# A change to a kernel

A Trainium2 kernel in raw Bass. Each change is traced through the code before it is run; then its result is given, and at the end why.

## The inputs

From the reference program:

~~~python
kernel_name = 'mk_xattn_ffn_d4_seqx_r8_d59ff1'
~~~

The reference program's inputs, by name, type and shape:

~~~text
x: float32 [4, 256, 128]
ctx_1024: float32 [4, 64, 128]
fside_SxS2_0: float32 [256, 64]
mask_BxS_bf1: bool [4, 256]
L0_xattn_Wq: float32 [128, 128]
L0_xattn_Wk: float32 [128, 128]
L0_xattn_Wv: float32 [128, 128]
L0_xattn_Wo: float32 [128, 128]
L0_ffn_Wr: float32 [128, 8]
L0_ffn_W1: float32 [8, 128, 512]
L0_ffn_W2: float32 [8, 512, 128]
L1_xattn_fm_w: float32 [8, 8]
L1_xattn_fm_b: float32 [8]
L1_xattn_fc_w: float32 [128, 256]
L1_xattn_fc_b: float32 [128]
L1_ffn_gate_w: float32 [16, 128]
L1_ffn_Wg: float32 [16, 512, 128]
L1_ffn_Wu: float32 [16, 512, 128]
L1_ffn_Wd: float32 [16, 128, 512]
L1_ffn_Sg: float32 [256, 128]
L1_ffn_Su: float32 [256, 128]
L1_ffn_Sd: float32 [128, 256]
L2_xattn_W_q: float32 [128, 128]
L2_xattn_W_k: float32 [128, 128]
L2_xattn_W_v: float32 [128, 128]
L2_xattn_W_o: float32 [128, 128]
L2_ffn_Wr: float32 [128, 16]
L2_ffn_Wg: float32 [16, 128, 64]
L2_ffn_Wu: float32 [16, 128, 64]
L2_ffn_Wd: float32 [16, 64, 128]
L2_ffn_Sg: float32 [128, 128]
L2_ffn_Su: float32 [128, 128]
L2_ffn_Sd: float32 [128, 128]
L3_xattn_Wq: float32 [16, 128, 64]
L3_xattn_Wk: float32 [16, 128, 64]
L3_xattn_Wv: float32 [16, 128, 64]
L3_xattn_Wo: float32 [1024, 128]
L3_ffn_router_w: float32 [8, 128]
L3_ffn_gate_w: float32 [8, 352, 128]
L3_ffn_up_w: float32 [8, 352, 128]
L3_ffn_down_w: float32 [8, 128, 352]
~~~

## The kernel

This version passes the check below. Parts that the changes do not touch are left out, as marked.

~~~python
import math
from contextlib import ExitStack
import concourse.bass as bass
from concourse import mybir
ALU = mybir.AluOpType
ACT = mybir.ActivationFunctionType
AX = mybir.AxisListType
F32 = mybir.dt.float32
BF16 = mybir.dt.bfloat16
I32 = mybir.dt.int32
U8 = mybir.dt.uint8
P = 128
D = 128
TOK = 1024
T = TOK // P
# ... lines 16 to 36 left out
def build(nc, x_in, ctxT, fside, qmask, aw0, aw1, fmT, fmb, fcb, aw2, aw3,
          wr0, wr1, wr2, wr3, fw0, fw1, fw2, fw3, sh1, sh2, out):
    with ExitStack() as ctx:
# ... lines 40 to 42 left out
        def S(name):
            if name not in sems:
                sems[name] = ctx.enter_context(nc.semaphore(name.replace(" ", "_")))
            return sems[name]
        bank = [ctx.enter_context(nc.psum_tensor(f"bank{i}", [P, 512], F32)) for i in range(8)]
# ... lines 48 to 67 left out
        zero_bf = sb("zero_bf", [P, 512], BF16)
# ... lines 69 to 237 left out
        def _(sp):
            x_t = x_in.rearrange("(t p) d -> p t d", p=P)
            sp.dma_start(x[:, 0:4, :], x_t[:, 0:4, :]).then_inc(S("x_in"), 16)
# ... lines 241 to 280 left out
            for p in range(2):
                sp.wait_ge(S(f"sent{p}"), 2 * 5 * 16)
# ... lines 283 to 302 left out
            for p in range(2):
                sp.wait_ge(S(f"sent{p}"), 160 + 8 * 16)
            xd_odd_t = xd_odd.rearrange("(t p) d -> p t d", p=P)
            for h, landed in enumerate(("x_in", "x_back")):
# ... lines 307 to 318 left out
            sp.wait_ge(S("rows_out"), 16 * T)
# ... lines 320 to 324 left out
        def _(pool):
# ... lines 326 to 340 left out
            def later_constants():
# ... lines 342 to 352 left out
                chain(pool.memset(zero_bf[:, :], 0.0))
# ... lines 354 to 431 left out
            def experts0():
# ... lines 433 to 439 left out
                def scatter(p, k):
                    pool.wait_ge(S("eo"), 5 * p + k + 1)
                    pool.indirect_dma_start(yd, bass.IndirectOffsetOnAxis(to_row[:, 5 * p + k:5 * p + k + 1], 0),
                                            eo0[:, 5 * (p % 2) + k, :], None, bounds_check=2 * TOK - 1, oob_is_err=False
                                            ).then_inc(S(f"sent{p % 2}"), 16)
# ... lines 445 to 450 left out
            def experts1():
# ... lines 452 to 456 left out
                def scatter_add(e):
                    pool.wait_ge(S("eo"), 20 + e + 1)
                    if e >= 2:
                        pool.wait_ge(S(f"sent{e % 2}"), 160 + 16 * (e // 2))
                    pool.indirect_dma_start(xd_odd if e % 2 else xd, bass.IndirectOffsetOnAxis(idx[:, e:e + 1], 0), eo[:, e % 3, :], None,
                                            compute_op=ALU.add).then_inc(S(f"sent{e % 2}"), 16)
# ... lines 463 to 506 left out
            for t in range(T):
                pool.indirect_dma_start(sdram, bass.IndirectOffsetOnAxis(pos[:, t:t + 1], 0), rows[:, t, :], None
                                        ).then_inc(S("rows_out"), 16)
# ... lines 510 to 514 left out
        def _(pe):
# ... lines 516 to 530 left out
                    pe.transpose(bank[2][:, 0:D], aw2_sb[:, 0, :], ident[:, :]).then_inc(S("wqT_mm"), 1)
                    for b in range(B):
                        mm = pe.matmul(bank[1][:, b * D:(b + 1) * D], ctx_dup[:, b].rearrange("p s k -> p (s k)"), aw2_sb[:, 2, :],
                                       start=True, stop=True)
                    mm.then_inc(S("vproj"), 1)
                elif layer == 0:
                    pe.wait_ge(S("aw0_in"), 32)
                    pe.matmul(bank[0][:, 0:BK], aw0_sb[:, 1, :], ctx_sb[:, :], start=True, stop=True).then_inc(S("proj"), 1)
                    keys0(0)
                    pe.wait_ge(S("ctx_in"), 48)
                    for b in range(B):
                        mm = pe.matmul(bank[3][:, b * D:(b + 1) * D], ctx_dup[:, b].rearrange("p s k -> p (s k)"), aw0_sb[:, 2, :],
                                       start=True, stop=True)
                    mm.then_inc(S("vproj"), 1)
                elif layer == 1:
                    pe.wait_ge(S("fm2"), 1)
                    for c in range(2):
                        pe.matmul(bank[c][:, 0:BK], fm2[:, c].rearrange("p h s e -> p (h s e)"), ctx_sb[:, :],
                                  start=True, stop=True).then_inc(S("proj"), 1)
                    for b in range(B):
                        pe.matmul(bank[2 + b][:, 0:256], ctx_dup[:, b].rearrange("p s k -> p (s k)"),
                                  fm2[:, :].rearrange("p c h s e -> p (c h s e)"), start=True, stop=True).then_inc(S("vproj"), 1)
            def values3():
                def proj(c):
                    if c >= 2:
                        pe.wait_ge(S("projT"), c - 1)
                    pe.matmul(bank[c % 2][:, 0:BK], aw3_sb[:, 2, c, :], ctx_sb[:, :], start=True, stop=True).then_inc(S("proj"), 1)
                def out(c):
                    pe.wait_ge(S("kblk"), 4 + c + 1)
                    if c >= 2:
                        pe.wait_ge(S("a_sb"), 6 + c - 1)
                    for b in range(B):
                        mm = pe.matmul(bank[2 + c % 2][:, b * D:(b + 1) * D], kblk[:, c % 2, b * P:(b + 1) * P],
                                       aw3_sb[:, 3, c, :], start=True, stop=True)
                    mm.then_inc(S("kmm"), 1)
                return proj, out
            def values3_first():
                proj, out = values3()
                pe.wait_ge(S("aw3_in"), 16)
                proj(0)
                proj(1)
                out(0)
                proj(2)
            def values3_beside(i):
                proj, out = values3()
                for c in ((), (), (3, 4), (), (), (5, 6), (), (), (7,), ())[i]:
                    proj(c)
                if i not in (2, 5, 8):
                    out((1, 2, None, 3, 4, None, 5, 6, None, 7)[i])
            def keys3():
                def proj(c):
                    if c >= 2:
                        pe.wait_ge(S("projT"), 11 + c - 1)
                    pe.matmul(bank[3 + c % 2][:, 0:BK], aw3_sb[:, 1, c, :], ctx_sb[:, :], start=True, stop=True).then_inc(S("proj"), 1)
                def out(c):
                    q = c // 2
                    if c == 2:
                        pe.wait_ge(S("projT"), 10 + 1)
                    if c % 2 == 0 and q >= 2:
                        pe.wait_ge(S("a_sb"), 14 + 2 * (q - 1))
                    pe.wait_ge(S("projT"), 11 + c + 1)
                    for s in range(2):
                        rows3 = slice(64 * s, 64 * s + 64)
                        mm = pe.matmul(bank[((5, 6), (7, 0))[q % 2][s]][:, (c % 2) * BK:(c % 2 + 1) * BK], aw3_sb[rows3, 0, c, :],
                                       kT3[rows3, c % 4, :], start=True, stop=True)
                        if c % 2:
                            mm.then_inc(S("kmm"), 1)
                proj(0)
                proj(1)
                for c in range(8):
                    out(c)
                    if c + 2 < 8:
                        proj(c + 2)
            def attention(layer):
# ... lines 605 to 610 stand in the diff
                    pe.wait_ge(S("a_sb"), 2)
                    pe.wait_ge(S("kblk"), 4)
                def turn_x(g, j):
                    pe.wait_ge(S("at_lg"), g + 1)
                    pe.wait_ge(S("at_xn"), g + 3)
                    pe.transpose(bank[2 * j][:, 0:P], xa[:, j, :], ident[:, :]).then_inc(S("at_xT"), 1)
                def scores(g, j, b):
                    pe.wait_ge(S("at_xTc"), g + 3)
                    for c in range(2):
                        mm = pe.matmul(bank[2 * j + c][:, :], xaT[:, j, :], A[:, b, 8 * c:8 * c + 8, :].rearrange("p h k -> p (h k)"),
                                       start=True, stop=True)
                    mm.then_inc(S("at_s"), 1)
                def turn(g, j):
                    if layer == 3:
                        pe.wait_ge(S("pnorm"), g - G0 + 1)
                    else:
                        pe.wait_ge(S("at_p"), g + 3)
                    for half in range(2):
                        pe.wait_ge(S("at_ptc"), 2 * g + 3 + half)
                        for q in range(4):
                            c = 4 * half + q
                            mm = pe.transpose(bank[4 + half][:, q * P:(q + 1) * P],
                                              pr[:, j, 2 * c:2 * c + 2, :].rearrange("p h k -> p (h k)"), ident[:, :])
                        mm.then_inc(S("at_pt"), 1)
                def values(g, j, b):
                    pe.wait_ge(S("at_res"), g + 1)
                    for half in range(2):
                        pe.wait_ge(S("at_ptc"), 2 * g + 5 + half)
                        for q in range(4):
                            c = 4 * half + q
                            lhs = PT[:, j, half, q * P:(q + 1) * P]
                            if layer == 3:
                                mm = pe.matmul(bank[6 + j][:, 0:D], lhs, VP3[:, b, c, :], start=(c == 0), stop=(c == PAIRS - 1))
                            else:
                                n = 2 * (nd + 1)
                                mm = pe.matmul(bank[6 + j][:, c * n:(c + 1) * n], lhs,
                                               vview(layer)[:, b, c].rearrange("p s n -> p (s n)"), start=True, stop=True)
                    mm.then_inc(S("at_o"), 1)
                def turn_out(g, j):
                    pe.wait_ge(S("at_on"), g + 3)
                    for c in range(nd // 8):
                        mm = pe.transpose(bank[6 + j][:, c * P:(c + 1) * P], on[:, j, c * P:(c + 1) * P], ident[:, :])
                    mm.then_inc(S("at_ot"), 1)
                def project(g, j):
                    pe.wait_ge(S("at_otc"), g + 3)
                    y = bank[6 + j][:, 256:256 + D]
                    pe.matmul(y, onT[:, j, 0:P], aw0_sb[:, 3, :], start=True, stop=True).then_inc(S("at_y"), 1)
                back = 1 if layer == 3 else 0
                for t in range(-2, T + 1):
                    if layer == 0 and t == -1:
                        keys0(1)
                    if t + 2 < T:
                        turn_x(G0 + t + 2, t % 2)
                    if layer == 0 and t == -1:
                        pe.wait_ge(S("v_sb"), 2)
                    if layer == 0 and t == 0:
                        pe.wait_ge(S("a_sb"), 6)
                    if 0 <= t - back < T:
                        turn(G0 + t - back, (t - back) % 2)
                    if t + 2 < T:
                        scores(G0 + t + 2, t % 2, (t + 2) // 2)
                    if layer != 3 and t >= 1:
                        turn_out(G0 + t - 1, (t - 1) % 2)
                    if 0 <= t - back < T:
                        values(G0 + t - back, (t - back) % 2, (t - back) // 2)
# ... lines 676 to 681 stand in the diff
                def query(b):
                    if b:
                        pe.wait_ge(S("mxT1"), b)
                    for k in range(2):
                        pe.wait_ge(S("xb2"), 2 * b + k + 1)
                        mm = pe.transpose(bank[4][:, k * P:(k + 1) * P], xb1[:, b % 2, k, :], ident[:, :])
                    mm.then_inc(S("xT2_mm"), 1)
                def features(b):
                    pe.wait_ge(S("xbT2"), b + 1)
                    for c in range(2):
                        mm = pe.matmul(bank[5][:, c * 256:(c + 1) * 256], fm2[:, c].rearrange("p h s e -> p (h s e)"), xbT1[:, b % 2, :],
                                       start=True, stop=True)
                    mm.then_inc(S("q2_mm"), 1)
                def row_scores(b):
                    pe.wait_ge(S("qT2"), b + 1)
                    for k in range(2):
                        for c in range(2):
                            if k:
                                pe.wait_ge(S("mx1"), 4 * b + c + 1)
                            pe.matmul(bank[4 + c][:, :], qf1[:, b % 2, c, k * P:(k + 1) * P],
                                      A[:, b, 8 * c:8 * c + 8, :].rearrange("p h k -> p (h k)"), start=True, stop=True).then_inc(S("s1_mm"), 1)
                def turn_max(b):
                    pe.wait_ge(S("mx1"), 4 * b + 4)
                    for k in range(2):
                        mm = pe.transpose(bank[4][:, k * P:(k + 1) * P], mx1[:, k].rearrange("p i g -> p (i g)"), ident[:, :])
                    mm.then_inc(S("mxT1_mm"), 1)
                def scores(b):
                    pe.wait_ge(S("mxT1"), b + 1)
                    for r in range(2):
                        for i in range(4):
                            if r == 0 and b >= 1:
                                pe.wait_ge(S("exp2"), 4 * (b - 1) + i + 1)
                            rows = slice(32 * i, 32 * i + 32)
                            pe.matmul(bank[i][:, r * 256:(r + 1) * 256],
                                      A[rows, b, 8 * r + 2 * i:8 * r + 2 * i + 2, :].rearrange("p h k -> p (h k)"),
                                      qf1[rows, b % 2, r, :], start=True, stop=False)
                        for i in range(4):
                            rows = slice(32 * i, 32 * i + 32)
                            mm = pe.matmul(bank[i][:, r * 256:(r + 1) * 256], less[rows, r].rearrange("p s k -> p (s k)"),
                                           mxT1[rows, b % 2, :], start=False, stop=True)
                            if r == 1:
                                mm.then_inc(S("s2_mm"), 1)
                def values(b):
                    if b >= 1:
                        pe.wait_ge(S("ob2"), b)
                        pe.wait_ge(S("res2"), 2 * b)
                    for dst, den in ((bank[6], False), (bank[7], True)):
                        for c in range(2):
                            for i in range(4):
                                if not den and c == 0:
                                    pe.wait_ge(S("exp2"), 4 * b + i + 1)
                                w = ones1[:, :, :] if den else vb1[:, b, 4 * c + i]
                                mm = pe.matmul(dst[32 * i:32 * i + 32, c * 256:(c + 1) * 256], w.rearrange("p s n -> p (s n)"),
                                               pe2[b % 2][:, i, c * 256:(c + 1) * 256], start=True, stop=True, skip_group_check=True)
                    mm.then_inc(S("o2_mm"), 1)
                def project(b):
                    pe.wait_ge(S("ob2"), b + 1)
                    for k in range(2):
                        y = bank[7][:, k * D:(k + 1) * D]
                        for c in range(2):
                            pe.matmul(y, ob1[b % 2][:, c, k * P:(k + 1) * P], aw1_sb[:, c, :], start=(c == 0), stop=False)
                        mm = pe.matmul(y, ones_row[:, :], fcb_row[:, :], start=False, stop=True)
                    mm.then_inc(S("y2_mm"), 1)
                query(0)
                features(0)
                row_scores(0)
                turn_max(0)
                for b in range(-1, B):
                    if b + 2 < B:
                        query(b + 2)
                    if b + 1 < B:
                        scores(b + 1)
                    if b >= 0:
                        project(b)
                    if b + 2 < B:
                        features(b + 2)
                        row_scores(b + 2)
                    if b + 1 < B:
                        values(b + 1)
                    if b + 2 < B:
                        turn_max(b + 2)
            def attention2():
                pe.wait_ge(S("wqT"), 1)
                keys3()
                def query(b):
                    for k in range(2):
                        pe.wait_ge(S("xb2"), 8 + 2 * b + k + 1)
                        if k == 0 and b >= 1:
                            pe.wait_ge(S("xbT2"), 4 + b)
                        mm = pe.transpose(bank[4][:, k * P:(k + 1) * P], xb2[:, b % 2, k, :], ident[:, :])
                    mm.then_inc(S("xT2_mm"), 1)
                    pe.wait_ge(S("xbT2"), 4 + b + 1)
                    if b >= 1:
                        pe.wait_ge(S("qT2"), 4 + b)
                    pe.matmul(bank[5][:, 0:256], wqT[:, :], xbT2[:, b % 2, :], start=True, stop=True).then_inc(S("q2_mm"), 1)
                def scores(b):
                    pe.wait_ge(S("qT2"), 4 + b + 1)
                    for r in range(2):
                        for i in range(4):
                            if r == 0 and b >= 1:
                                pe.wait_ge(S("exp2"), 16 + 4 * (b - 1) + i + 1)
                            rows = slice(32 * i, 32 * i + 32)
                            mm = pe.matmul(bank[i][:, r * 256:(r + 1) * 256], kb2[rows, b, r, :, :].rearrange("p s k -> p (s k)"),
                                           qT2[rows, b % 2, :], start=True, stop=True)
                            if r == 1:
                                mm.then_inc(S("s2_mm"), 1)
                def values(b):
                    pe.wait_ge(S("clip2"), 2 * b + 2)
                    if b >= 1:
                        pe.wait_ge(S("ob2"), 4 + b)
                    for c0, den in ((0, False), (256, True)):
                        for r in range(2):
                            for j in range(4):
                                w = ones2[:, r, :] if den else vb2[:, b, j, r, :]
                                mm = pe.matmul(bank[6][32 * j:32 * j + 32, c0:c0 + 256], w, pe2[b % 2][:, j, r * 256:(r + 1) * 256],
                                               start=(r == 0), stop=(r == 1), skip_group_check=True)
                    mm.then_inc(S("o2_mm"), 1)
                def project(b):
                    pe.wait_ge(S("ob2"), 4 + b + 1)
                    if b >= 1:
                        pe.wait_ge(S("res2"), 8 + 2 * b)
                    for k in range(2):
                        mm = pe.matmul(bank[7][:, k * D:(k + 1) * D], ob2[:, b % 2, k * P:(k + 1) * P], aw2_sb[:, 3, :],
                                       start=True, stop=True)
# ... lines 806 to 811 stand in the diff
                pe.wait_ge(S("v2"), 4)
                for b in range(B):
                    if b + 1 < B:
                        scores(b + 1)
                    values(b)
                    if b + 2 < B:
                        query(b + 2)
                    project(b)
            def normed(layer):
                for t in range(T):
                    pe.wait_ge(S("f_xn"), T * layer + t + 1)
                    src = rows[:, t, 0:P] if layer == 3 else xn[:, t, :]
                    mm = pe.transpose(bank[t // 4][:, (t % 4) * P:(t % 4 + 1) * P], src, ident[:, :])
                    if t % 4 == 3:
                        mm.then_inc(S("f_xT"), 1)
                pe.wait_ge(S("wr_in"), 64)
                for t in range(T):
                    if t % 4 == 0:
                        pe.wait_ge(S("f_xTc"), 2 * layer + t // 4 + 1)
                    mm = pe.matmul(bank[5 if layer < 3 else 2][:, t * E[layer]:(t + 1) * E[layer]], xnT[:, t * P:(t + 1) * P], wr_sb[layer][:, :],
                                   start=True, stop=True)
                mm.then_inc(S("router"), 1)
            def ranks(flags, n, e):
                pe.matmul(bank[5][:, 0:n], tri_bf[:, :], flags[:, 0:n], start=True, stop=False)
                for k in range(1, T):
                    mm = pe.matmul(bank[5][:, k * e:n], ones_bf[:, :], flags[:, 0:n - k * e], start=False, stop=(k == T - 1))
                return mm
            def search(layer):
                n, e = NP[layer], E[layer]
                for i in range(DIGITS):
                    pe.wait_ge(S("compared"), DIGITS * layer + i + 1)
                    for t in range(T):
                        mm = pe.matmul(bank[4][:, 0:7 * e], ones_bf[:, :], ind[:, t, 0:7 * e], start=(t == 0), stop=(t == T - 1))
                    mm.then_inc(S("counted"), 1)
                    if layer == 0:
                        values3_beside(i)
                    if layer == 1:
                        shared1_beside(i)
                pe.wait_ge(S("tied"), layer + 1)
                for t in range(T):
                    pe.matmul(bank[4][:, 0:e], ones_bf[:, :], above[:, t * e:(t + 1) * e], start=(t == 0), stop=(t == T - 1))
# ... lines 853 to 858 stand in the diff
            def add_out(layer):
                pe.wait_ge(S("f_yT"), 2)
                for t in range(T):
                    mm = pe.transpose(bank[t // 4][:, (t % 4) * P:(t % 4 + 1) * P],
                                      yT[:, t // 4, (t % 4) * P:(t % 4 + 1) * P], ident[:, :])
                    if t % 4 == 3:
                        mm.then_inc(S("f_out"), 1)
            def gated_steps(layer, steps, q0, wg, wu, wd, src, flag):
                ns = len(steps)
                def up(s):
                    m, n, k = steps[s]
                    r = s % 2
                    pe.wait_ge(S(f"h{layer}"), q0 + (s + CREDIT - 1))
                    pe.matmul(bank[2 * r][0:k, :], wg(m), src[:, n * 512:(n + 1) * 512], start=True, stop=True)
                    pe.matmul(bank[2 * r + 1][0:k, :], wu(m), src[:, n * 512:(n + 1) * 512],
                              start=True, stop=True).then_inc(S(f"gu{layer}"), 1)
                def down(s):
                    m, n, k = steps[s]
                    pe.wait_ge(S(f"h{layer}"), q0 + (s + CREDIT + 1))
                    mm = pe.matmul(bank[6 + n][:, :], wd(m)[0:k, :], hh[0:k, s % 2, :], start=False, stop=flag and s >= ns - 1,
                                   skip_group_check=True)
                    mm.then_inc(S(f"down{layer}"), 1)
                return up, down
            def experts0():
                pe.wait_ge(S("large"), 1)
                pe.wait_ge(S("b_p"), 1)
                pe.wait_ge(S("num_t"), 1)
                for g in range(2):
                    for t in range(T):
                        mm = pe.matmul(bank[5][0:96, g * P:(g + 1) * P], large[0][:, t, 4 * g:4 * g + 4, :].rearrange("p e c -> p (e c)"),
                                       b_num[:, t, g].rearrange("p k e c -> p (k e c)"), start=(t == 0), stop=(t == T - 1))
                mm.then_inc(S("tok_mm"), 1)
                pe.wait_ge(S("spread"), 1)
                for g in range(2):
# ... lines 893 to 898 stand in the diff
                    for k in blocks:
                        if k % 3 == 0:
                            pe.wait_ge(S(f"gathered{2 * p + k // 3}"), (3 - k // 3) * 16)
                        mm = pe.transpose(bank[2 + k // 3][:, (k % 3) * P:(k % 3 + 1) * P], xgr0[:, 5 * p + k, 0:D], ident[:, :])
                        if k % 2 == 0 and k:
                            mm.then_inc(S("x_T"), 1)
                def up(s):
                    e, m = divmod(s, 4)
                    if m == 0:
                        pe.wait_ge(S(f"w_in{e % 4}"), 16 * (e // 4 + 1))
                        pe.wait_ge(S("x_Tc"), e + 1)
                    if s >= 2:
                        pe.wait_ge(S("x_h"), s - 1)
                    cols = slice((e % 2) * CAP[0], (e % 2 + 1) * CAP[0])
                    pe.matmul(bank[s % 2][:, 0:CAP[0]], wring[:, e % 4, m * P:(m + 1) * P], xgT0[:, (e // 2) % 2, cols],
                              start=True, stop=True).then_inc(S("x_up"), 1)
                def down(s):
                    e, m = divmod(s, 4)
                    pe.wait_ge(S("x_h"), s + 1)
                    if m == 0 and e >= 2:
                        pe.wait_ge(S("yT0"), e - 1)
                    pe.matmul(bank[6 + e % 2][:, 0:CAP[0]], wring[:, e % 4, 512 + m * P:512 + (m + 1) * P], hh[:, s % 4, 0:CAP[0]],
                              start=(m == 0), stop=(m == 3)).then_inc(S("x_down"), 1)
                def turn_out(e):
                    pe.wait_ge(S("yT0"), e + 1)
                    p, blocks = e // 2, ((0, 1), (2, 3, 4))[e % 2]
                    if p:
                        pe.wait_ge(S("eo"), 5 * (p - 1) + blocks[-1] + 1)
                    for i, k in enumerate(blocks):
                        mm = pe.transpose(bank[4 + e % 2][:, i * P:(i + 1) * P], yT0[:, k * P:(k + 1) * P], ident[:, :])
                    mm.then_inc(S("y0_T"), 1)
                pe.wait_ge(S("a_sb"), 6 + 8)
                turn_in(0, (0, 1, 2))
                for s in range(32):
                    if s == 2:
                        turn_in(0, (3, 4))
                    if s % 8 == 6 and s // 8 + 1 < 4:
                        turn_in(s // 8 + 1, range(5))
                    up(s)
                    if s >= 2:
                        down(s - 2)
                    if s >= 6 and s % 4 == 2:
                        turn_out((s - 6) // 4)
                down(30)
                down(31)
                turn_out(7)
            def experts2():
                open_sums()
                def up(q, wg, wu, u):
                    r, cols = q % 2, slice((q % 2) * 512, (q % 2 + 1) * 512)
                    pe.wait_ge(S("h2"), q + (CREDIT - 1))
                    pe.matmul(bank[2 * r][:, :], wg, xnT[:, cols], start=True, stop=True)
                    if u is not None:
                        pe.matmul(bank[4 + r][:, :], pair_of[:, u, :, :].rearrange("p s m -> p (s m)"), gT3[:, cols],
                                  start=True, stop=True)
                    pe.matmul(bank[2 * r + 1][:, :], wu, xnT[:, cols], start=True, stop=True).then_inc(S("gu2"), 1)
                def down(q, wd):
                    pe.wait_ge(S("h2"), q + (CREDIT + 1))
                    pe.matmul(bank[6 + q % 2][:, :], wd, hh[:, q % 2, :], start=False, stop=False,
                              skip_group_check=True).then_inc(S("down2"), 1)
# ... lines 959 to 964 stand in the diff
                mm.then_inc(S("gates_T"), 1)
                down(0, sh2_sb[:, 2, :])
                down(1, sh2_sb[:, 2, :])
                pe.wait_ge(S("gT3"), 1)
                for q in range(2, 18):
                    u = (q - 2) // 2
                    w = wring[:, u % 2, :]
                    if q % 2 == 0:
                        pe.wait_ge(S(f"w_in{u % 2}"), 16 * (u // 2 + (LOADS[2][u % 2] + 1)))
                    up(q, w[:, 0:P], w[:, P:2 * P], u)
                    if q > 2:
                        down(q - 1, wring[:, ((q - 3) // 2) % 2, 2 * P:3 * P])
                down(17, wring[:, 1, 2 * P:3 * P])
            def experts3():
                n = NP[3]
                pe.wait_ge(S("chosen"), 1)
                for t in range(T):
                    pe.matmul(bank[4][:, 0:8], ones_bf[:, :], oh_bf[:, t * 8:(t + 1) * 8], start=(t == 0), stop=(t == T - 1))
                ranks(oh_bf, n, 8).then_inc(S("places"), 1)
# ... lines 984 to 989 stand in the diff
                        pe.wait_ge(S("x_Tc"), 24 + b - 1)
                    pe.transpose(bank[b % 2][:, 0:P], slots[:, b, 0:P], ident[:, :]).then_inc(S("x_T"), 1)
                def up(b):
                    pe.wait_ge(S("x_Tc"), 24 + b + 1)
                    if b >= 2:
                        pe.wait_ge(S("x_sg"), 16 + b - 1)
                    pe.matmul(bank[2 + b % 2][:, 0:F3_I], x3T[:, b % 2, :], w3[:, bass.ds(base[b], F3_I)], start=True, stop=True)
                    if b >= 2:
                        pe.wait_ge(S("x_h"), 48 + b - 1)
                    pe.matmul(bank[4 + b % 2][:, 0:F3_I], x3T[:, b % 2, :], w3[:, bass.ds(base[b] + F3_I, F3_I)],
                              start=True, stop=True).then_inc(S("x_up"), 1)
                def turn_hidden(b):
                    pe.wait_ge(S("x_h"), 48 + b + 1)
                    if b:
                        pe.wait_ge(S("x_hTc"), 16 + b)
                    for m in range(3):
                        mm = pe.transpose(bank[6][:, m * P:(m + 1) * P], h3[:, b % 2, m * P:(m + 1) * P], ident[:, :])
                    mm.then_inc(S("x_hT"), 1)
                def down(b):
                    pe.wait_ge(S("x_hTc"), 16 + b + 1)
                    if b:
                        pe.wait_ge(S("eo"), 36 + b)
                    for m in range(3):
                        mm = pe.matmul(bank[7][:, 0:D], hT3[:, b % 2, m * P:(m + 1) * P],
                                       w3[:, bass.ds(base[b] + (2 * F3_I + m * P), D)], start=(m == 0), stop=(m == 2))
                    mm.then_inc(S("x_down"), 1)
                turn_in(0)
                up(0)
                turn_in(1)
                for b in range(BLOCKS):
                    turn_hidden(b)
                    if b + 1 < BLOCKS:
                        up(b + 1)
                    if b + 2 < BLOCKS:
                        turn_in(b + 2)
                    down(b)
            def shared1():
                def up(s, which):
                    m, n = s % 2, s // 2
                    if s >= 2:
                        pe.wait_ge(S("sg1") if which == 0 else S("h1"), s - 1)
                    mm = pe.matmul(bank[2 * m + which][:, :], sh1_sb[:, 2 * which + m, :], xnT[:, n * 512:(n + 1) * 512], start=True, stop=True)
                    if which == 1:
                        mm.then_inc(S("gu1"), 1)
                def down(t):
                    pe.wait_ge(S("h1"), 2 * (t // 4) + 2)
                    for m in range(2):
                        mm = pe.matmul(bank[6 + t // 4][:, (t % 4) * P:(t % 4 + 1) * P],
                                       hh[:, 2 * (t // 4) + m, (t % 4) * P:(t % 4 + 1) * P], sh1_sb[:, 4 + m, :],
                                       start=(m == 0), stop=(m == 1), skip_group_check=True)
                    if t % 4 == 3:
                        mm.then_inc(S("down1"), 1)
                return up, down
            def shared1_first():
                up, down = shared1()
                pe.wait_ge(S("sh_in"), 32)
                for s in range(2):
                    up(s, 0)
                    up(s, 1)
            def shared1_beside(i):
                up, down = shared1()
                if i < 4:
                    up(2 + i // 2, i % 2)
                elif i < 8:
                    down(2 * i - 8)
                    down(2 * i - 7)
            def experts1():
                out = bank[5][:, 0:256]
                def ab(v, t):
                    return v[:, t].rearrange("p e c -> p (e c)")
                pe.wait_ge(S("large"), 2)
                pe.wait_ge(S("a_p"), 1)
                for t in range(T):
                    pe.matmul(out, ab(a_num[0], t), ab(large[1], t), start=(t == 0), stop=False)
                pe.wait_ge(S("num_t"), 2)
                for t in range(1, T):
                    mm = pe.matmul(out, ab(a_num[1], t), ab(large[1], t), start=False, stop=(t == T - 1))
                mm.then_inc(S("tok_mm"), 1)
# ... lines 1068 to 1073 stand in the diff
                    pe.transpose(bank[4][:, 0:P], xgr[:, e % 4, 0:D], ident[:, :]).then_inc(S("x_T"), 1)
                def up_x(e):
                    pe.wait_ge(S(f"w_in{e % 4}"), 16 * (LOADS[1][e % 4] + e // 4 + 1))
                    pe.wait_ge(S("x_Tc"), 8 + e + 1)
                    if e >= 2:
                        pe.wait_ge(S("x_sg"), e - 1)
                    pe.matmul(bank[e % 2][:, :], xgT[:, e % 2, :], wring[:, e % 4, 0:512], start=True, stop=True)
                    if e >= 2:
                        pe.wait_ge(S("x_h"), 32 + e - 1)
                    pe.matmul(bank[2 + e % 2][:, :], xgT[:, e % 2, :], wring[:, e % 4, 512:1024], start=True, stop=True
                              ).then_inc(S("x_up"), 1)
                def turn_hidden(e):
                    pe.wait_ge(S("x_h"), 32 + e + 1)
                    if e >= 2:
                        pe.wait_ge(S("x_hTc"), e - 1)
                    for m in range(4):
                        mm = pe.transpose(bank[5 + e % 2][:, m * P:(m + 1) * P], hh[:, e % 2, m * P:(m + 1) * P], ident[:, :])
                    mm.then_inc(S("x_hT"), 1)
                def down_x(e):
                    pe.wait_ge(S("x_hTc"), e + 1)
                    if e:
                        pe.wait_ge(S("eo"), 20 + e)
                    for m in range(4):
                        mm = pe.matmul(bank[7][:, 0:D], hh[:, 2 + e % 2, m * P:(m + 1) * P],
                                       wring[:, e % 4, 1024 + m * P:1024 + (m + 1) * P], start=(m == 0), stop=(m == 3))
                    mm.then_inc(S("x_down"), 1)
                turn_in(0)
                up_x(0)
                turn_in(1)
                for e in range(16):
                    turn_hidden(e)
                    if e + 1 < 16:
                        up_x(e + 1)
                    if e + 2 < 16:
                        turn_in(e + 2)
                    down_x(e)
            def close_sums(layer):
                for c in range(2):
                    mm = pe.matmul(bank[6 + c][:, :], zero_bf[:, 0:P], zero_bf[:, :], start=False, stop=True, skip_group_check=True)
                    mm.then_inc(S("f_sum"), 1)
            pe.wait_ge(S("const"), 1)
            for layer in range(4):
                if layer in attn_layers:
                    prep(layer)
                    attention2() if layer == 2 else attention1() if layer == 1 else attention(layer)
# ... lines 1119 to 1124 stand in the diff
                    if layer == 1:
                        shared1_first()
                    if layer < 2:
                        search(layer)
                    if layer == 0:
                        experts0()
                    elif layer == 1:
                        experts1()
                    elif layer == 2:
                        experts2()
                    else:
                        experts3()
                    if layer == 2:
                        close_sums(2)
                        add_out(2)
        @block.scalar
        def _(act):
            def copy(dst, src):
                return act.activation(dst, src, ACT.Copy)
            def keys0(half, groups):
                for i in groups:
                    act.wait_ge(S("kmm"), 4 * half + i + 1)
                    copy(A[:, 2 * half:2 * half + 2, 4 * i:4 * i + 4, :],
                         bank[4 + i][:, :].rearrange("p (b j k) -> p b j k", b=2, j=4)).then_inc(S("a_sb"), 1)
            def values0():
                act.wait_ge(S("vclear"), 1)
                act.wait_ge(S("vproj"), 1)
                v = vview(0)
                src = bank[3][:, :].rearrange("p (b c s n) -> p b c s n", b=B, c=PAIRS, s=2)
                for s in range(2):
                    copy(v[64 * s:64 * s + 64, :, :, s, 0:ND[0]], src[64 * s:64 * s + 64, :, :, s, :]).then_inc(S("v_sb"), 1)
            def prep(layer):
                nd = ND[layer]
                if layer == 2:
                    act.wait_ge(S("attn_done"), 2)
                    act.wait_ge(S("proj"), 11 + 1)
                    copy(projT[:, 0, :], bank[0][:, 0:BK]).then_inc(S("projT"), 1)
                    act.wait_ge(S("wqT_mm"), 1)
                    copy(wqT[:, :], bank[2][:, 0:D]).then_inc(S("wqT"), 1)
                    keys3()
                    act.wait_ge(S("vclear"), 2 + 1)
                    act.wait_ge(S("vproj"), 5 + 1)
                    src = bank[1][:, :].rearrange("p (b j r s n) -> p b j r s n", b=B, j=4, r=2, s=2)
                    for r in range(2):
                        for half in range(2):
                            rows, c0 = slice(64 * half, 64 * half + 64), 16 * r + 8 * half
                            copy(vb2[rows, :, :, r, c0:c0 + 8], src[rows, :, :, r, half, :]).then_inc(S("v2"), 1)
                elif layer == 0:
                    keys0(0, range(2))
                elif layer == 1:
                    act.wait_ge(S("bias_col"), 1)
                    act.wait_ge(S("attn_done"), 1)
                    for c in range(2):
                        act.wait_ge(S("proj"), 9 + c + 1)
                        act.activation(projT[:, c, :], bank[c][:, 0:BK], ACT.Exp, bias=bias_col[:, 0:1]).then_inc(S("projT"), 1)
                    act.wait_ge(S("vclear"), 1 + 1)
                    act.wait_ge(S("vbias"), B)
                    for b in range(B):
                        src = kblk[:, b // 2, (b % 2) * 512:(b % 2) * 512 + 256].rearrange("p (c s n) -> p c s n", c=PAIRS, s=2)
                        for s in range(2):
                            act.activation(vb1[64 * s:64 * s + 64, b, :, s, :], src[64 * s:64 * s + 64, :, s, :],
                                           ACT.Exp).then_inc(S("v_sb"), 1)
            def values3():
                def proj_out(c):
                    act.wait_ge(S("proj"), 1 + c + 1)
                    if c >= 2:
                        act.wait_ge(S("kblk"), 4 + c - 1)
                    copy(projT[:, c % 2, :], bank[c % 2][:, 0:BK]).then_inc(S("projT"), 1)
                proj_out(0)
                for c in range(8):
                    if c + 1 < 8:
                        proj_out(c + 1)
                    act.wait_ge(S("kmm"), 8 + c + 1)
# ... lines 1198 to 1403 left out
        def _(dve):
# ... lines 1405 to 1432 left out
                dve.tensor_scalar(sgn_i[:, :], chan_i[:, :], 3, 1, ALU.logical_shift_right, ALU.bitwise_and).then_inc(S("dve_step"), 1)
                dve.tensor_scalar(chan_i[:, :], chan_i[:, :], 15, None, ALU.bitwise_and).then_inc(S("dve_step"), 1)
# ... lines 1435 to 1822 left out
            def experts0():
# ... lines 1824 to 1828 left out
                for e in range(8):
# ... lines 1830 to 1836 left out
                    if p >= 2:
                        dve.wait_ge(S(f"sent{p % 2}"), (p // 2) * 5 * 16)
# ... lines 1839 to 1854 left out
            def experts1():
# ... lines 1856 to 1861 left out
                def finish(e):
                    dve.wait_ge(S("x_down"), 32 + e + 1)
                    if e >= 3:
                        dve.wait_ge(S(f"sent{(e - 3) % 2}"), 160 + 16 * ((e - 3) // 2 + 1))
# ... lines 1866 to 1907 left out
            for t in range(T):
                if t % 4 == 0:
                    dve.wait_ge(S("x_back") if t else S("x_in"), 16)
                tile_stats(t)
            for layer in range(4):
                if layer in attn_layers:
                    if layer == 2:
                        keys3()
                        for t in range(T):
                            if t % 4 == 0:
                                dve.wait_ge(S("x_back") if t else S("x_in"), 48)
# ... lines 1919 to 1936 left out
def kernel(**inputs):
# ... lines 1938 to 1953 left out
    arrays = {
        "x_in": g["x"].reshape(1024, 128),
# ... lines 1956 to 1990 left out
~~~

## The check

Each version is built for the chip and then run in the instruction-level simulator with its race detector on. The run must end, and the outputs must be finite and agree with the reference within bounds. A version can fail by a data race, a semaphore race, a deadlock, NaN or inf, wrong values, a read of memory that it has not written, or a refusal by the build. The simulator fills memory that was never written with NaN and refuses most reads of bytes that still belong to an earlier tile.

## Change 1, to the kernel above

~~~diff
--- before.py
+++ after.py
@@ -605,6 +605,7 @@
                 nd = ND[layer]
                 G0 = {0: 0, 3: 8}[layer]
                 if layer == 3:
+                    keep_busy(5, 3)
                     pe.wait_ge(S("a_sb"), 14 + 8)
                     pe.wait_ge(S("a_sb"), 6 + 8)
                 else:
@@ -676,6 +677,9 @@
                     if layer != 3 and t >= 1:
                         project(G0 + t - 1, (t - 1) % 2)
             def attention1():
+                for p in range(2):
+                    pe.wait_ge(S(f"sent{p}"), 160)
+                keep_busy(14, 7)
                 pe.wait_ge(S("kblk"), 12 + 8)
                 pe.wait_ge(S("v_sb"), 2 + 8)
                 pe.wait_ge(S("less"), 1)
@@ -806,6 +810,8 @@
                     mm.then_inc(S("y2_mm"), 1)
                 pe.wait_ge(S("kblk"), 20 + 2)
                 pe.wait_ge(S("a_sb"), 14 + 8)
+                pe.wait_ge(S("x_in"), 48)
+                keep_busy(8, 7)
                 query(0)
                 scores(0)
                 query(1)
@@ -853,6 +859,10 @@
                 ranks(tied, n, e).then_inc(S("tie_ranks"), 1)
                 pe.wait_ge(S("taken"), layer + 1)
                 ranks(taken, n, e).then_inc(S("slot_ranks"), 1)
+                keep_busy(10, 0)
+            def keep_busy(n, free):
+                for _ in range(n):
+                    pe.matmul(bank[free][:, :], zero_bf[:, 0:P], zero_bf[:, :], start=True, stop=True)
             def open_sums():
                 for c in range(2):
                     pe.matmul(bank[6 + c][:, :], zero_bf[:, 0:P], zero_bf[:, :], start=True, stop=False, skip_group_check=True)
@@ -893,6 +903,7 @@
                     mm = pe.matmul(bank[4][:, 10 * g:10 * g + 10], spread0[:, g].rearrange("p a c -> p (a c)"), of_block[:, :],
                                    start=True, stop=True)
                 mm.then_inc(S("idx_mm"), 1)
+                keep_busy(8, 0)
                 def turn_in(p, blocks):
                     if p:
                         pe.wait_ge(S("x_Tc"), 2 * p)
@@ -959,6 +970,7 @@
                 pe.wait_ge(S("sh_in"), 32)
                 up(0, sh2_sb[:, 0, :], sh2_sb[:, 1, :], None)
                 up(1, sh2_sb[:, 0, :], sh2_sb[:, 1, :], None)
+                keep_busy(10, 5)
                 pe.wait_ge(S("gates"), 1)
                 for t in range(T):
                     mm = pe.transpose(bank[4][0:48, :].bitcast(BF16)[:, t * P:(t + 1) * P], gparts[:, t, :], ident_bf[:, :])
@@ -984,6 +996,8 @@
                 pe.wait_ge(S("block_experts"), 1)
                 base = [pe.value_load(eoff[0:1, b:b + 1], min_val=0, max_val=7 * F3_UNIT) for b in range(BLOCKS)]
                 pe.wait_ge(S("w3_in"), 16 * 8)
+                pe.wait_ge(S("rows_out"), 16 * T)
+                keep_busy(12, 6)
                 def turn_in(b):
                     pe.wait_ge(S(f"slots_in{b // 5}"), 16)
                     if b >= 2:
@@ -1068,6 +1082,7 @@
                 pe.wait_ge(S("spread"), 2)
                 pe.matmul(bank[4][:, 0:16], spread[:, :, :].rearrange("p a b -> p (a b)"), hm8[:, :], start=True, stop=True
                           ).then_inc(S("idx_mm"), 1)
+                keep_busy(8, 0)
                 def turn_in(e):
                     pe.wait_ge(S(f"gathered{e % 4}"), 16 * (3 - e % 2) + 16 * (e // 4 + 1))
                     pe.wait_ge(S("x_Tc"), 8 + e)
@@ -1119,6 +1134,7 @@
                 if layer in route_layers():
                     pe.wait_ge(S("banks_free_a"), layer + 1)
                     pe.wait_ge(S("const"), 2)
+                    keep_busy(5, 3)
                     normed(layer)
                     if layer == 0:
                         values3_first()
~~~

### Trace

1. The hunks in order.
 - `attention(3)`: five zero matmuls into bank 3 before the `a_sb` waits.
 - `attention1`: PE waits `sent0` and `sent1` ≥ 160, then 14 matmuls into bank 7.
 - `attention2`: PE waits `x_in` ≥ 48, then 8 into bank 7.
 - `search`: 10 into bank 0 at the end, plus the new `keep_busy(n, free)`, which reads `zero_bf` and writes all 512 columns.
 - `experts0`: 8 into bank 0 after `idx_mm`.
 - `experts2`: 10 into bank 5 after `up(1)` and before `gates`.
 - `experts3`: wait `rows_out` ≥ 128, then 12 into bank 6.
 - `experts1`: 8 into bank 0 after `idx_mm`.
 - Layer loop: 5 into bank 3 before `normed(layer)`.

2. Operand legality. `zero_bf` is `[P, 512]` BF16, so the stationary operand is 128x128 and the moving one 128x512. The output is 512 fp32, one 2 KiB bank. Each matmul has `start=True`, so it clears and overwrites the whole bank; any data still needed there becomes zero. The builder gets nothing illegal.

3. Is `zero_bf` written first? Pool writes it by `chain(pool.memset(zero_bf[:, :], 0.0))` in `later_constants`. The earliest filler is at layer 0, after `pe.wait_ge(S("const"), 2)`. The increment line is left out; the two-stage `const` fits the memset being covered. `open_sums` already reads `zero_bf` behind that same wait.

4. Bank 3 before `normed`. In layer 0 the last scores are t=5, j=1, banks 2 and 3, g=7. `turn(7, 1)` waits `at_p` ≥ 10, that tile's probabilities, which follow its score reads. In layer 1, `values(3)` waits `exp2` up to 16, covering bank 3. In layer 2, `values(3)` waits `clip2` ≥ 8, behind the exponentials. Layer 3 uses `pnorm` 8. `banks_free_a` is also met first. Nothing live remains in bank 3.

5. Bank 3 at the start of `attention(3)`. Its last user is `experts2` `up(17)`, r=1, banks 2 and 3. `down(17)` waits `h2` ≥ 17+CREDIT+1, the hidden product of that step. `add_out(2)` uses banks 0 and 1. The old tenant has been read.

6. Bank 7 in `attention1`. In `experts0` the last tenant is e=7, and `turn_out(7)` waits `yT0` ≥ 8. Printed `prep(1)` lines use banks 0 and 1, then 2 to 5. For the waits: each parity of pairs gives 2 x 5 x 16 = 160, and all those scatters need only `eo`, fed by PE work already issued. The later scatter-adds need experts1, so 160 means all ten landed, and no cycle forms.

7. Bank 7 in `attention2`. `keys3` puts q=1 and q=3 in banks 7 and 0; the copies give `a_sb` two per q, ending at 14+8. The line `pe.wait_ge(S("a_sb"), 14 + 8)` stands above the filler. `x_in` 48 is also what DVE waits for before layer 2, and its load needs `sent` 288, already owed to earlier experts. That wait can be met.

8. Bank 0 at the end of `search`. In layer 0, `proj(6)` writes bank 0. `out(7)` at i=9 waits `kblk` ≥ 12, behind the `projT` copy of c=6. In layer 1, `up(2, 0)` writes bank 0 and `down(7)` waits `h1` ≥ 4, past its gate read. Nothing reads bank 0 again until `up` in either expert phase rewrites it with `start=True`, on the same PE queue. The Trainium skill's page on TensorE says matmuls start and complete in program order, so the fillers in `experts0` and `experts1` are harmless too.

9. Bank 6 in `experts3`. The old tenant is attention(3)'s output for even tiles. The `rows` scattered under `rows_out` hold values normalised after those outputs were added. 16 x T = 128 matches eight scatters, and they depend on `pos`, whose counts PE issued before. This place is ordered.

10. Bank 5 in `experts2`. Who has bank 5 then? `normed(2)` ends with `pe.matmul(bank[5 if layer < 3 else 2][:, t * E[layer]:...` for t=0..7 and `mm.then_inc(S("router"), 1)`. So bank 5 holds layer 2's router logits, and a vector or scalar instruction must read them to produce `gates`.

11. Does PE learn that they were read before the filler? After `router`, layer 2 skips `search`. PE runs `open_sums()` into banks 6 and 7, `pe.wait_ge(S("sh_in"), 32)` (a weight load), then `up(0)` and `up(1)`. Their waits are `h2` ≥ CREDIT-1 and ≥ CREDIT, below the CREDIT+1 that `down(0)` needs, so they rest on seed increments and on no finished step. With `u` None they write banks 0 to 3 only. Then comes `keep_busy(10, 5)`, and only afterwards `pe.wait_ge(S("gates"), 1)`, the first wait tied to the logits.

12. Could the seeds of `h2` be given after the logits are read? Their lines are left out; no printed line shows it, and banks 0 to 3 do not need such an order. In the version before, bank 5 is first written at q=3 (`bank[4 + r]`, r=1), after `gates`, so it needed no other guard. The filler moves that first write ahead of the guard.

13. The consequence. The PE write of bank 5 and the other engine's read of the logits share bank and quadrants. The Trainium skill's page on PSUM says two engines there at once raise a collision, and that guarding goes by bank and quadrant. If the filler lands first, the logits are also zero. The four `up` matmuls give the reader under a microsecond, which is time and not order.

14. Weighing. Banks 0, 3, 6 and 7 each have a wait tying their old reader to PE. Bank 5 in layer 2 has none in print, and the hidden `h2` seeds are the only way it could be closed. The forecast is an unordered write after read on bank 5, reported as a data race before any wrong value is compared.

Verdict before the run: it fails with a data race (chance of passing: 35 in 100).

### Result

The version failed with a data race.

~~~text
PsumBankConflict: PSUM bank conflict (core 0): DVE READ(bank5) and the earlier PE WRITE(bank5) both use PSUM bank 5, partitions 0-31, and nothing orders them: the earlier instruction is PE instruction #1247 and engine DVE is only synchronized with PE instructions through #1232.
Prior Instruction I-2593 :  PE Matmult out=[dt.float32@bank5_set:[[512, 128], [1, 512]]] in=[dt.bfloat16@zero_bf_set:[[512, 128], [1, 512]], dt.bfloat16@zero_bf_set:[[512, 128], [1, 128]]] start_tensor_calc=True stop_tensor_calc=True tile_size=(128, 128) tile_position=(0, 0) 
Current Instruction I-5825 : DVE TensorReduce wait:S[router]>=3 out=[dt.float32@rm_set:[[8, 128], [1, 8]]] in=[dt.float32@bank5_set:[[512, 128], [16, 8], [1, 16]]] op=AluOpType.max axis=AxisListType.X  update:S[dve_step]++1
~~~

## Trying a fix

Steps 10 to 12 found this. PE #1247 is a `zero_bf` filler; the DVE TensorReduce waiting `router` >= 3 reads layer 2's logits in bank 5, with DVE synchronized only through #1232. `keep_busy(10, 5)` needs an already released bank; `query(3)` leaves bank 4 behind its `xbT2` >= 8 wait.

~~~diff
--- before.py
+++ after.py
@@ -971,5 +971,5 @@
                 up(0, sh2_sb[:, 0, :], sh2_sb[:, 1, :], None)
                 up(1, sh2_sb[:, 0, :], sh2_sb[:, 1, :], None)
-                keep_busy(10, 5)
+                keep_busy(10, 4)
                 pe.wait_ge(S("gates"), 1)
                 for t in range(T):
~~~

The fillers leave the logits alone. Bank 4 was last filled in `query(3)`, whose `xbT2` wait covers the likely only reader; `normed(2)`, `open_sums` and both `up` calls avoid it. The `gparts` transposes overwrite it later on the PE queue. The risks are a left-out reader of bank 4, or the untested bank 6 filler and `rows_out` wait in `experts3`. The other printed fillers have waits behind their old readers, so a pass is likely. Chance of passing: 88 in 100.

The patched version passed the check.

The run confirms that bank 4 is free at the filler and that no second fault stood behind the first; the patched version was not run on a chip. The patch cures the fault: all ten fillers stay before `gates`, no wait is added, and nothing is given up. That the `xbT2` copy is the only reader of bank 4 rested on left-out lines, and the other hunks were not tested alone.

## Why change 1 failed

The deciding rule comes from both the message and the Trainium skill's PSUM page: two engines may not use one bank and quadrant unordered. Before the change, the `gates` wait stood above PE's next write of bank 5 and protected the logits.

A chip would be exposed too, though this was not run. By the PSUM page an overlap raises a collision error and spoils the read.

The trace in hindsight. The forecast was right, and by the real cause. Steps 10 to 12 decided it.

One side remark in step 13 is not supported: "The four `up` matmuls give the reader under a microsecond". The time depends on the clock of the array, which no printed line fixes, and the remark leaves out the two `open_sums` matmuls that come first. The verdict does not rest on it.

Step 12 left open whether the unprinted `h2` seeds follow the logit reads; the first result settles that they do not order this read. Step 3 rested on the unprinted `const` increment. The patched version keeps the other fillers as they were, and the check accepts them.

To carry over. When a dummy PE matmul is added as filler, find the last data left in its target bank and every access that another engine still makes to that bank and quadrant. Where there is such an access, a PE wait that proves it finished, directly or through other engines, must stand above the filler, not just below it.
